# A change to a kernel

A Trainium2 kernel in raw Bass. Each change is traced through the code before it is run; then its result is given, and at the end why.

## The inputs

From the reference program:

~~~python
kernel_name = 'mk_flamingo_gated_d1_seqx_r4_573a83'
~~~

The reference program's inputs, by name, type and shape:

~~~text
x: float32 [16, 128, 256]
ctx_1024: float32 [16, 128, 256]
g_xattn: float32 [1]
g_ffn: float32 [1]
L0_xattn_Wq: float32 [256, 256]
L0_xattn_bq: float32 [256]
L0_xattn_Wk: float32 [256, 256]
L0_xattn_bk: float32 [256]
L0_xattn_Wv: float32 [256, 256]
L0_xattn_bv: float32 [256]
L0_xattn_Wo: float32 [256, 256]
L0_xattn_bo: float32 [256]
L0_ffn_Wg: float32 [256, 16]
L0_ffn_W1: float32 [16, 256, 512]
L0_ffn_b1: float32 [16, 512]
L0_ffn_W11: float32 [16, 256, 512]
L0_ffn_b11: float32 [16, 512]
L0_ffn_W2: float32 [16, 512, 256]
L0_ffn_b2: float32 [16, 256]
L0_ffn_Ws1: float32 [256, 1024]
L0_ffn_bs1: float32 [1024]
L0_ffn_Ws11: float32 [256, 1024]
L0_ffn_bs11: float32 [1024]
L0_ffn_Ws2: float32 [1024, 256]
L0_ffn_bs2: float32 [256]
~~~

## The kernel

This version passes the check below. Parts that the changes do not touch are left out, as marked.

~~~python
from contextlib import ExitStack
import concourse.bass as bass
from concourse import mybir
P = 128
F32 = mybir.dt.float32
F32R = mybir.dt.float32r
I32 = mybir.dt.int32
U32 = mybir.dt.uint32
ALU = mybir.AluOpType
ACT = mybir.ActivationFunctionType
AX = mybir.AxisListType
TILES = 16
D = 256
DC = D // P
CTX = 128
NH = 16
DH = D // NH
# ... lines 18 to 21 left out
E = 16
HID = 512
HC = HID // P
SHID = 1024
SC = SHID // P
HALVES = SHID // HID
EPS = 1e-5
SCALE = DH ** -0.5
PAIRS = TILES // 2
UNITS = 4
TOKENS = TILES * P
TOPK = 2
BLOCKS = (TOPK * TOKENS + E * (P - 1)) // P
ROWS = BLOCKS * P
XBUFS = 4
AHEAD = 6
LOOPED = (BLOCKS - 1 - AHEAD) // 4 * 4
ITEMS = E + 2
USLOTS = 2
WSLOTS = 3
UCOLS = 2 * DC * HID
DCOLS = HC * D
BCOLS = 2 * HID + D
# ... lines 45 to 50 stand in the diff
C_IE = C_HM + HG
C_IB = C_IE + E
C_IT = C_IB + BLOCKS
CONSTS = C_IT + TILES
B_Q, B_K, B_V, B_S1, B_S11 = 0, DC, 2 * DC, 3 * DC, 3 * DC + SC
BIASES = 3 * DC + 2 * SC
def flamingo_layer(nc, x, ctx_t, attn_w, col_bias, bo, g_xattn, g_ffn, w_gate, up_w, down_w, expert_bias,
                   bs2, consts, out):
    es = ExitStack()
    with es:
        def sb(name, shape, dt=F32):
            return es.enter_context(nc.sbuf_tensor(name, shape, dt))
        def sem(name):
            return es.enter_context(nc.semaphore(name))
        sorted_x = nc.dram_tensor("sorted_x", (ROWS, D), F32, kind="Internal").ap()
        sorted_y = nc.dram_tensor("sorted_y", (ROWS, D), F32, kind="Internal").ap()
        big = es.enter_context(nc.psum_tensor("big", [P, 2, 2, 512], F32))
        mid = es.enter_context(nc.psum_tensor("mid", [P, 2, 512], F32))
        work = es.enter_context(nc.psum_tensor("work", [P, 512], F32))
        last = es.enter_context(nc.psum_tensor("last", [P, 512], F32))
        zbank = (last, work)
        const = sb("const", [P, CONSTS])
        ident = const[:, C_ID:C_ID + P]
        bias = sb("bias", [P, BIASES])
        tanh_g = sb("tanh_g", [P, 2])
        gates_in = sb("gates_in", [P, 2])
        x_all = sb("x_all", [P, TILES, D])
        xf_all = sb("xf_all", [P, TILES, D])
        xfT_hi = sb("xfT_hi", [P, DC, TOKENS], F32R)
        xfT_lo = sb("xfT_lo", [P, DC, TOKENS], F32R)
        bs2_bc = sb("bs2_bc", [P, D])
        u_hi = sb("u_hi", [P, USLOTS, UCOLS], F32R)
        u_lo = sb("u_lo", [P, USLOTS, UCOLS], F32R)
        dring = sb("dring", [P, WSLOTS, DCOLS])
        bring = sb("bring", [P, WSLOTS, BCOLS])
        xsT_hi = sb("xsT_hi", [P, 2, D], F32R)
        xsT_lo = sb("xsT_lo", [P, 2, D], F32R)
# ... lines 88 to 111 left out
        wqkvo = part(4 * DC * D).rearrange("p (w c n) -> p w c n", w=4, c=DC)
        vpad = part(2 * UNITS * HG * CW).rearrange("p (s u h c) -> p s u h c", s=2, u=UNITS, h=HG)
        xn = part(2 * D).rearrange("p (b n) -> p b n", b=2)
        xnT = part(DC * 2 * P).rearrange("p (c n) -> p c n", c=DC)
        ctxT = part(DC * 2 * CTX).rearrange("p (c n) -> p c n", c=DC)
        qT = part(DC * 2 * P).rearrange("p (c n) -> p c n", c=DC)
        kT = part(DC * 2 * CTX).rearrange("p (c n) -> p c n", c=DC)
        outT = part(UNITS * P).rearrange("p (u q) -> p u q", u=UNITS)
        bo_bc = part(D)
        bo_g = part(D)
        taken[0] = 0
        gshT = part(2 * HC * 512).rearrange("p (s c n) -> p s c n", s=2, c=HC)
# ... lines 124 to 127 left out
        blocks_at = taken[0]
        hb1 = part(2 * HID).rearrange("p (s n) -> p s n", s=2)
        hb11 = part(2 * HID).rearrange("p (s n) -> p s n", s=2)
        gg = part(2 * HID).rearrange("p (s n) -> p s n", s=2)
        gT = part(2 * HID).rearrange("p (s c n) -> p s c n", s=2, c=HC)
        xs = part(XBUFS * D).rearrange("p (s n) -> p s n", s=XBUFS)
        ysb = part(2 * D).rearrange("p (s n) -> p s n", s=2)
        raw = part(2 * UCOLS).rearrange("p (s n) -> p s n", s=2)
        raw_first = dring[:, 1:WSLOTS, :].rearrange("p s n -> p (s n)")
        yg_a = xf_all[:, :, :].rearrange("p (t k) n -> p t k n", k=TOPK)
        yg_b = arena[:, blocks_at:blocks_at + GATHERS * TOPK * D].rearrange("p (t k n) -> p t k n", t=GATHERS, k=TOPK)
        xfs = sb("xfs", [P, 2, D])
        xfT = sb("xfT", [P, DC, 2 * P])
        wg_pad = sb("wg_pad", [P, DC, P])
        stats = sb("stats", [P, 2, 6])
        mv1 = sb("mv1", [P, 2, 2])
        mv2 = sb("mv2", [P, 2, 2])
        ve1 = sb("ve1", [P, 2])
        ve2 = sb("ve2", [P, 2])
        rs1 = sb("rs1", [P, 2])
        rs2 = sb("rs2", [P, 2])
        mhalf = sb("mhalf", [P, 1])
        carrier = sb("carrier", [P, 1])
        pool_mark = sb("pool_mark", [P, 1])
        head_mask = sb("head_mask", [P, RH])
        nmax = sb("nmax", [P, 2, HG])
        rsum = sb("rsum", [P, 2, HG])
        rinv = sb("rinv", [P, 2, HG])
        gT_ready = sem("gT_ready")
        kT_ready = sem("kT_ready")
        qT_ready = sem("qT_ready")
        xfT_kept = sem("xfT_kept")
        xfT_ps = sem("xfT_ps")
        xfT_ready = sem("xfT_ready")
        xnT_ps = sem("xnT_ps")
        xnT_ready = sem("xnT_ready")
        xsT_ready = sem("xsT_ready")
        const_loaded = sem("const_loaded")
        bias_loaded = sem("bias_loaded")
        x_head_loaded = sem("x_head_loaded")
        x_next_loaded = sem("x_next_loaded")
        x_loaded = sem("x_loaded")
        ctx_loaded = sem("ctx_loaded")
        qk_w_loaded = sem("qk_w_loaded")
# ... lines 172 to 246 left out
        z_ps = sem("z_ps")
        z_taken = sem("z_taken")
# ... lines 249 to 255 left out
        combined = sem("combined")
# ... lines 257 to 261 left out
        def _(sp):
# ... lines 263 to 266 left out
            sp.dma_start(bias[:, :], col_bias).then_inc(bias_loaded, 16)
# ... lines 268 to 277 left out
            def load_down(i):
                done = w_odd if i % 2 else w_even
                sp.dma_start(dring[:, i % WSLOTS, :], down_w[i]).then_inc(done, 16)
                if 0 < i <= E:
                    sp.dma_start(bring[:, i % WSLOTS, :], expert_bias[i - 1].partition_broadcast(P)).then_inc(done, 16)
            sp.wait_ge(exps_done, 1)
            sp.wait_ge(xs_zero, 1)
            for r in range(0, BLOCKS, ZROWS):
                n = min(ZROWS, BLOCKS - r)
                sp.dma_start(sorted_x[r * P:(r + n) * P, :].rearrange("(p t) n -> p t n", p=P),
                             dring[:, :, :].rearrange("p s (t n) -> p (s t) n", n=D)[:, 0:n, :]).then_inc(zeroed, 16)
# ... lines 289 to 297 left out
            with sp.Fori(0, LAST - 1) as j:
# ... lines 299 to 313 left out
            for i in range(3, ITEMS):
# ... lines 315 to 317 left out
                if i == 3:
                    sp.wait_ge(z_ps, TILES)
                else:
                    end = sp.value_load(blk_end[0:1, bass.ds(i - WSLOTS - 1, 1)], min_val=1, max_val=BLOCKS)
# ... lines 322 to 324 left out
        def _(pe):
            mm, tr = nc.tensor.matmul, nc.tensor.transpose
            def project_xnT(j, bank=work):
                pe.wait_ge(xn_ready, 2 * j + 2)
                for b in range(2):
                    for c in range(DC):
                        i = tr(bank[:, (2 * c + b) * P:(2 * c + b + 1) * P], xn[:, b, c * P:(c + 1) * P], ident)
                i.then_inc(xnT_ps, 1)
            def project(w, src, done, bank):
                for m in range(DC):
                    for c in range(DC):
                        i = mm(bank[:, m * 2 * P:(m + 1) * 2 * P], wqkvo[:, w, c, m * P:(m + 1) * P], src[:, c, :],
                               start=(c == 0), stop=(c == DC - 1))
# ... lines 338 to 344 left out
            def project_v(j, bank=work):
                for b in range(2):
                    for c in range(DC):
                        i = mm(bank[:, b * D:(b + 1) * D], ctxT[:, c, b * CTX:(b + 1) * CTX], wqkvo[:, 2, c, :],
                               start=(c == 0), stop=(c == DC - 1))
                i.then_inc(v_ps, 1)
            def scores(j, u):
                b, m = divmod(u, 2)
# ... lines 353 to 356 left out
                if not (isinstance(n, int) and n < 2):
                    pe.wait_ge(exps_done, n - 1)
                for r in range(RT):
                    strip = slice(r * P // RT, (r + 1) * P // RT)
                    i = mm(big[:, u % 2, r, :], qT[strip, m, b * P:(b + 1) * P],
                           kblk[strip, u % 2, :, :].rearrange("p h k -> p (h k)"), start=True, stop=True)
                i.then_inc(scores_ready, 1)
            def transpose_probs(j, u):
                n = 4 * j + u
                pe.wait_ge(probs_ready, n + 1)
                for g in range(2):
                    if not (isinstance(n, int) and n < 1):
# ... lines 369 to 372 left out
            def weigh_values(j, u, slot):
                n = 4 * j + u
                pe.wait_ge(v_copied, j + 1)
                if not (isinstance(n, int) and n < 1):
                    pe.wait_ge(heads_copied, n)
                pe.wait_ge(pt_copied, 2 * n + 2)
                for half in range(2):
                    for s in range(P // CW):
                        h = 2 * s + half
                        i = mm(last[s * CW:(s + 1) * CW, 0:P], vpad[:, slot, u, h, :], pT[:, h // 4, h % 4, :],
                               start=(half == 0), stop=(half == 1))
                i.then_inc(av_ready, 1)
            def project_out(j, b):
                pe.wait_ge(heads_copied, 4 * j + 2 * b + 2)
                for m in range(DC):
                    i = mm(work[:, 0:D], outT[:, 2 * b + m, :], wqkvo[:, 3, m, :], start=(m == 0), stop=(m == DC - 1))
                i.then_inc(o_ps, 1)
            def transpose_xf(j):
                pe.wait_ge(xf_ready, 2 * j + 2)
                for b in range(2):
                    for c in range(DC):
                        i = tr(work[:, (2 * c + b) * P:(2 * c + b + 1) * P], xfs[:, b, c * P:(c + 1) * P], ident)
                i.then_inc(xfT_ps, 1)
            def router(j):
                pe.wait_ge(xfT_ready, j + 1)
                for b in range(2):
                    for c in range(DC):
                        i = mm(work[:, b * P:(b + 1) * P], xfT[:, c, b * P:(b + 1) * P], wg_pad[:, c, :],
                               start=(c == 0), stop=(c == DC - 1))
                i.then_inc(lg_ps, 1)
            def pair(j, slot, ahead, ahead2, behind):
                for u in range(UNITS):
# ... lines 405 to 408 left out
                    if behind and u == 0:
                        pe.wait_ge(lg_taken, j - 1) if not isinstance(j, int) or j > 1 else pe.wait_ge(xnT_ready, j + 2)
# ... lines 411 to 433 left out
                        router(j - 1)
                    weigh_values(j, u, slot)
            pe.wait_ge(const_loaded, 16)
            project_xnT(0, mid[:, 0, :])
            pe.wait_ge(qk_w_loaded, 16)
            project_k(0)
            project_q(0, last)
            pe.wait_ge(vo_w_loaded, 16)
            project_v(0, mid[:, 1, :])
            scores(0, 0)
            pe.wait_ge(kT_ready, 1)
            project_xnT(1)
            scores(0, 1)
            pe.wait_ge(v_copied, 1)
            pe.wait_ge(wg_loaded, 16)
            pair(0, 0, True, True, False)
            pair(1, 1, True, True, True)
            with pe.Fori(1, LAST // 2) as i:
                for q in range(2):
# ... lines 453 to 466 stand in the diff
                        w_hi, w_lo = u_hi[:, slot, o:o + P], u_lo[:, slot, o:o + P]
                        mm(big[:, c % 2, w, :], w_hi, x_hi[k], start=(k == 0), stop=False)
# ... lines 469 to 517 stand in the diff
                pe.wait_ge(xs_loaded[q], 4 * (b - q) + 16)
                if not (isinstance(b, int) and b < 1):
                    pe.wait_ge(xsT_ready, b)
                for c in range(DC):
                    i = tr(work[:, c * P:(c + 1) * P], xs[:, q, c * P:(c + 1) * P], ident)
                i.then_inc(xs_ps, 1)
            def up(b, p):
                item = item_of(b)
                slot = pe.snap(item % USLOTS)
                pe.wait_ge(split_done, pe.snap(item + 1))
                pe.wait_ge(w_even, pe.snap(32 * (item // 2) + 32))
                pe.wait_ge(w_odd, pe.snap(32 * ((item + 1) // 2)))
                pe.wait_ge(xsT_ready, b + 1)
                if not (isinstance(b, int) and b < 2):
                    pe.wait_ge(h_taken, b - 1)
                for w in range(2):
                    for k in range(DC):
                        o = (w * DC + k) * HID
                        x_hi, x_lo = xsT_hi[:, p, k * P:(k + 1) * P], xsT_lo[:, p, k * P:(k + 1) * P]
                        mm(big[:, p, w, :], x_hi, u_hi[:, slot, o:o + HID], start=(k == 0), stop=False)
                        mm(big[:, p, w, :], x_hi, u_lo[:, slot, o:o + HID], start=False, stop=False)
                        i = mm(big[:, p, w, :], x_lo, u_hi[:, slot, o:o + HID], start=False, stop=(k == DC - 1))
                i.then_inc(up_ps, 1)
            def transpose_hidden(b, p):
                pe.wait_ge(g_ready, b + 1)
                if not (isinstance(b, int) and b < 1):
                    pe.wait_ge(gT_ready, b)
                for c in range(HC):
                    i = tr(mid[:, 0, c * P:(c + 1) * P], gg[:, p, c * P:(c + 1) * P], ident)
                i.then_inc(gt_ps, 1)
            def down(b, p):
                slot = pe.snap(item_of(b) % WSLOTS)
                pe.wait_ge(gT_ready, b + 1)
                if not (isinstance(b, int) and b < 1):
                    pe.wait_ge(y_ready, b)
                for c in range(HC):
                    i = mm(mid[:, 1, 0:D], gT[:, p, c, :], dring[:, slot, c * D:(c + 1) * D], start=(c == 0), stop=(c == HC - 1))
# ... lines 555 to 561 stand in the diff
                    up(n + 1, 1 - p)
                if rows:
                    transpose_rows(n + 3, (q + 3) % XBUFS)
# ... lines 565 to 576 stand in the diff
            transpose_hidden(0, 0)
            for n in range(1, 5):
                slot(n, n % XBUFS, True, True)
            with pe.Fori(1, LOOPED // 4) as i:
                for q in range(1, 5):
                    slot(4 * i + q, q % XBUFS, True, True)
            for n in range(LOOPED + 1, BLOCKS - 1):
# ... lines 584 to 601 stand in the diff
            nc.scalar.activation(tanh_g[:, :], gates_in[:, :], ACT.Tanh).then_inc(tanh_ready, 1)
            def exps(j, u):
                n = 4 * j + u
                act.wait_ge(negmax_ready, n + 1)
                if not (isinstance(n, int) and n < 2):
                    act.wait_ge(pt_ready, 2 * n - 2)
                for h in range(HG):
                    i = nc.scalar.activation(probs[:, u % 2, h, :], big[:, u % 2, h // 4, (h % 4) * CTX:(h % 4 + 1) * CTX],
                                             ACT.Exp, bias=nmax[:, u % 2, h:h + 1], accum_out=rsum[:, u % 2, h:h + 1])
                i.then_inc(exps_done, 1)
            def copy_probs(j, u):
                n = 4 * j + u
                if not (isinstance(n, int) and n < 1):
                    act.wait_ge(av_ready, n)
                for g in range(2):
                    act.wait_ge(pt_ready, 2 * n + g + 1)
                    nc.scalar.activation(pT[:, g, :, :].rearrange("p h q -> p (h q)"), mid[:, g, :], ACT.Copy) \
                        .then_inc(pt_copied, 1)
            def copy_heads(j, u):
                n = 4 * j + u
                act.wait_ge(av_ready, n + 1)
                nc.scalar.activation(outT[:, u, :], last[:, 0:P], ACT.Identity, bias=bias[:, B_V + u % 2:B_V + u % 2 + 1]) \
# ... lines 624 to 639 left out
            exps(0, 0)
            exps(0, 1)
            pair(0, True, True)
            with act.Fori(1, LAST - 1) as j:
                pair(j, True, True)
            pair(LAST - 1, True, False)
            pair(LAST, False, False)
            def shared_silu(s, c):
                n = HC * s + c
                o = B_S1 + HC * (s // (TILES // GROUP)) + c
                act.wait_ge(sh_ps, n + 1)
                if n >= 2:
                    act.wait_ge(gsh_ready, n - 1)
                nc.scalar.activation(sil[:, c % 2, :], big[:, c % 2, 0, :], ACT.Silu, bias=bias[:, o:o + 1]) \
                    .then_inc(silu_ready, 1)
            for s in range(4):
                for c in range(HC):
                    shared_silu(s, c)
            act.wait_ge(gate_exp_in, 1)
            nc.scalar.activation(gtmp[:, 1, :], gtmp[:, 0, :], ACT.Exp).then_inc(gate_exp, 1)
# ... lines 660 to 666 stand in the diff
            def copy_hidden(b, p):
                act.wait_ge(gt_ps, b + 1)
                if not (isinstance(b, int) and b < 2):
                    act.wait_ge(down_ps, b - 1)
                nc.scalar.activation(gT[:, p, :, :].rearrange("p c n -> p (c n)"), mid[:, 0, :], ACT.Copy).then_inc(gT_ready, 1)
            def load_rows(b, q):
                act.wait_ge(xs_ps, b - XBUFS + 1)
                act.dma_start(xs[:, q, :], sorted_x[bass.ds(b * P, P), :]).then_inc(xs_loaded[q], 16)
            def store_rows(b, p):
                act.wait_ge(y_ready, b + 1)
                act.dma_start(sorted_y[bass.ds(b * P, P), :], ysb[:, p, :]).then_inc(y_st_odd if p else y_st_even, 16)
            def slot(n, q, rows, store, ahead):
                if rows:
                    load_rows(n + AHEAD, (q + AHEAD) % XBUFS)
                if ahead:
                    silu(n + 1, 1 - q % 2)
                copy_hidden(n, q % 2)
                if store:
                    store_rows(n - 2, q % 2)
            act.wait_ge(scattered, 16 * TILES * TOPK)
            load_rows(4, 0)
            load_rows(5, 1)
            silu(0, 0)
            load_rows(6, 2)
            silu(1, 1)
            copy_hidden(0, 0)
            for n in range(1, 5):
                slot(n, n % XBUFS, True, n > 1, True)
            with act.Fori(1, LOOPED // 4) as i:
                for q in range(1, 5):
                    slot(4 * i + q, q % XBUFS, True, True, True)
            for n in range(LOOPED + 1, BLOCKS):
                slot(n, n % XBUFS, n + AHEAD < BLOCKS, True, n + 1 < BLOCKS)
            for b in range(BLOCKS - 2, BLOCKS):
                store_rows(b, b % 2)
            for s in range(4, 8):
                for c in range(HC):
# ... lines 704 to 710 stand in the diff
        def _(dve):
            v = nc.vector
            links = [0, 0]
            base = [0]
            def link(ins):
                links[0] += 1
# ... lines 717 to 723 stand in the diff
                carry()
                link(v.bn_aggr(mv[:, b, :], stats[:, b, :]))
                v.tensor_scalar(ve[:, b:b + 1], mv[:, b, 1:2], EPS, None, ALU.add).then_inc(done, 1)
            def ln1_stats(j, b):
                norm_var(x_all[:, 2 * j + b, :], mv1, ve1, b, ln1_var)
            def ln1_apply(j, b):
                dve.wait_ge(ln1_rstd, 2 * j + b + 1)
                if not (isinstance(j, int) and j < 1):
                    dve.wait_ge(xnT_ps, j)
                v.tensor_scalar(xn[:, b, :], x_all[:, 2 * j + b, :], mv1[:, b, 0:1], rs1[:, b:b + 1],
                                ALU.subtract, ALU.mult).then_inc(xn_ready, 1)
            def add_attention(j, b):
                n = 2 * j + b
                dve.wait_ge(o_ps, n + 1)
                dve.wait_ge(x_biased, j + 1)
                v.scalar_tensor_tensor(out=x_all[:, n, :], in0=work[:, 0:D], scalar=tanh_g[:, 0:1], in1=x_all[:, n, :],
                                       op0=ALU.mult, op1=ALU.add).then_inc(o_taken, 1)
                dve.wait_ge(o_taken, n + 1)
                norm_var(x_all[:, n, :], mv2, ve2, b, ln2_var)
            def ln2_apply(j, b):
                n = 2 * j + b
                dve.wait_ge(ln2_rstd, n + 1)
                if not (isinstance(j, int) and j < 1):
# ... lines 747 to 749 left out
            def row_max(j, u):
                n = 4 * j + u
                dve.wait_ge(scores_ready, n + 1)
                v.reduce_max(nmax[:, u % 2, :], big[:, u % 2, :, :].rearrange("p a (h k) -> p (a h) k", k=CTX), AX.X,
                             negate=True).then_inc(negmax_ready, 1)
            def row_inv(j, u):
                n = 4 * j + u
                dve.wait_ge(exps_done, n + 1)
                if not (isinstance(n, int) and n < 2):
                    dve.wait_ge(probs_ready, n - 1)
                v.reciprocal(rinv[:, u % 2, :], rsum[:, u % 2, :]).then_inc(rinv_ready, 1)
            def copy_xnT(j, bank=work):
                dve.wait_ge(xnT_ps, j + 1)
                if not (isinstance(j, int) and j < 1):
                    dve.wait_ge(q_ps, j)
                v.tensor_copy(xnT.rearrange("p c n -> p (c n)"), bank[:, :]).then_inc(xnT_ready, 1)
            def copy_k(j):
                dve.wait_ge(k_ps, j + 1)
                if not (isinstance(j, int) and j < 1):
                    dve.wait_ge(kblk_ready, 4 * j)
                for m in range(DC):
                    i = v.tensor_scalar(kT[:, m, :], work[:, m * 2 * P:(m + 1) * 2 * P], bias[:, B_K + m:B_K + m + 1], None, ALU.add)
                i.then_inc(kT_ready, 1)
            def copy_q(j, bank=work):
                dve.wait_ge(q_ps, j + 1)
                if not (isinstance(j, int) and j < 1):
                    dve.wait_ge(scores_ready, 4 * j)
                for m in range(DC):
                    i = v.tensor_scalar(qT[:, m, :], bank[:, m * 2 * P:(m + 1) * 2 * P], bias[:, B_Q + m:B_Q + m + 1], SCALE,
                                        ALU.add, ALU.mult)
                i.then_inc(qT_ready, 1)
            def copy_v(j, slot, bank=work):
                dve.wait_ge(v_ps, j + 1)
                if not (isinstance(j, int) and j < 2):
# ... lines 784 to 786 left out
            def copy_xfT(j):
                dve.wait_ge(xfT_ps, j + 1)
                if not (isinstance(j, int) and j < 1):
# ... lines 790 to 796 left out
            def choose(j):
# ... lines 798 to 806 left out
                v.tensor_copy(top2[:, :, bass.ds(2 * j, 2)], top8[:, :, 0:TOPK].rearrange("p b k -> p k b"))
                link(v.tensor_copy(idxf[:, :, :], idx8[:, :, 0:TOPK].rearrange("p b k -> p k b")))
                link(v.tensor_tensor(chosen[:, :, bass.ds(2 * j, 2), :],
                                     const[:, C_IE:C_IE + E].unsqueeze(1).unsqueeze(1).to_broadcast([P, TOPK, 2, E]),
                                     idxf[:, :, :].unsqueeze(3).to_broadcast([P, TOPK, 2, E]), ALU.is_equal))
            def pair(j, slot, ahead, behind, ahead2):
                for u in range(UNITS):
# ... lines 814 to 819 left out
                    elif ahead:
                        row_inv(j + 1, 0)
                    if behind and u < 2:
                        add_attention(j - 1, u)
                    if ahead2 and u < 2:
                        ln1_stats(j + 2, u)
                    if ahead and u < 2:
                        (copy_k, copy_q)[u](j + 1)
                    if behind and u < 2:
                        ln2_apply(j - 1, u)
                    if ahead and u == 2:
                        copy_v(j + 1, 1 - slot)
                    if ahead2 and u == 2:
                        for b in range(2):
                            ln1_apply(j + 2, b)
                    if behind and u == 2:
                        copy_xfT(j - 1)
                    if ahead2 and u == 3:
                        copy_xnT(j + 2)
                    if behind and u == 3:
                        choose_copy(j - 1)
                        choose(j - 1)
            v.memset(mhalf[:, :], -0.5).then_inc(half_ready, 1)
            v.memset(wg_pad[:, :, :], 0.0).then_inc(wg_zero, 1)
            v.memset(vpad, 0.0).then_inc(vpad_zero, 1)
            dve.wait_ge(x_head_loaded, 16)
            for b in range(2):
                ln1_stats(0, b)
            for b in range(2):
                ln1_apply(0, b)
            copy_xnT(0, mid[:, 0, :])
            dve.wait_ge(x_next_loaded, 16)
            for b in range(2):
                ln1_stats(1, b)
            dve.wait_ge(bias_loaded, 16)
            copy_k(0)
            copy_q(0, last)
            dve.wait_ge(vpad_zero, 1)
            copy_v(0, 0, mid[:, 1, :])
            for b in range(2):
                ln1_apply(1, b)
            copy_xnT(1)
            row_max(0, 0)
            row_max(0, 1)
# ... lines 864 to 869 left out
            LINKS = 2 * (2 * 2 + 2 * 2 + 4)
            with dve.Fori(1, LAST // 2) as i:
                base[0] = (i - 1) * LINKS
                for q in range(2):
                    pair(2 * i + q, q, True, True, True)
            assert links[0] - before == LINKS, links[0] - before
            base[0] = (LAST // 2 - 2) * LINKS
            pair(LAST - 1, 0, True, True, False)
            pair(LAST, 1, False, True, False)
            def copy_rows(b, p):
                dve.wait_ge(xs_ps, b + 1)
                if not (isinstance(b, int) and b < 2):
                    dve.wait_ge(up_ps, b - 1)
                v.tensor_copy(xsT_hi[:, p, :], work[:, 0:D]).then_inc(rows_hi, 1)
                dve.wait_ge(rows_hi, b + 1)
                v.tensor_tensor(xsT_lo[:, p, :], work[:, 0:D], xsT_hi[:, p, :], ALU.subtract).then_inc(xsT_ready, 1)
            def shared_hidden(s, chunks):
                for c in chunks:
                    n = HC * s + c
# ... lines 889 to 896 stand in the diff
                for t in tiles:
# ... lines 898 to 908 stand in the diff
                shared_hidden(0, [b])
            copy_xfT(LAST)
            shared_hidden(0, [2])
            choose_copy(LAST)
            choose(LAST)
            def r3(i):
                return rt[:, i, :].rearrange("p (t e) -> p t e", t=TILES)
            ins = v.tensor_tensor(r3(0), chosen[:, 0, :, :], chosen[:, 1, :, :], ALU.add)
            ins.then_inc(onehots_ready, 1)
            v.tensor_tensor(gtmp[:, 0, :], top2[:, 1, :], top2[:, 0, :], ALU.subtract).then_inc(gate_exp_in, 1)
            shared_hidden(0, [3])
            dve.wait_ge(rank_ps, 1)
            link(v.tensor_copy(rt[:, 1, :], mid[:, 1, 0:TILES * E]))
            cur, nxt, step = 1, 2, 1
            while step < TILES:
                v.tensor_copy(r3(nxt)[:, 0:step, :], r3(cur)[:, 0:step, :])
                link(v.tensor_tensor(r3(nxt)[:, step:, :], r3(cur)[:, step:, :], r3(cur)[:, :TILES - step, :], ALU.add))
                cur, nxt = nxt, 3 if nxt == 2 else 2
                step *= 2
# ... lines 928 to 940 left out
                step *= 2
            ends = cnt[:, c_cur, :]
            v.tensor_copy(blk_end[:, :], ends)
            link(v.tensor_tensor(blk_cmp[:, :, :], ends.unsqueeze(1).to_broadcast([P, BLOCKS, E]),
                                 const[:, C_IB:C_IB + BLOCKS].unsqueeze(2).to_broadcast([P, BLOCKS, E]), ALU.is_le))
            link(v.tensor_reduce(blk_f[:, :], blk_cmp[:, :, :], AX.X, ALU.add))
            v.tensor_scalar(blk_item[:, :], blk_f[:, :], float(E - 1), 1.0, ALU.min, ALU.add).then_inc(table_ready, 1)
            shared_hidden(1, [1])
            link(v.tensor_tensor(cnt[:, 5, :], ends, cnt[:, 0, :], ALU.subtract))
            link(v.tensor_tensor(r3(other), r3(cur), r3(1), ALU.subtract))
            link(v.scalar_tensor_tensor(out=r3(cur), in0=cnt[:, 5, :].unsqueeze(1).to_broadcast([P, TILES, E]), scalar=float(P),
                                        in1=r3(other), op0=ALU.mult, op1=ALU.add))
            ins = v.tensor_tensor(r3(other), r3(cur), mid[:, 0, 0:TILES * E].rearrange("p (t e) -> p t e", t=TILES), ALU.add)
            ins.then_inc(rank_taken, 1)
            dve.wait_ge(rank_taken, 1)
            for k in range(TOPK):
                link(v.tensor_tensor(r3(0), chosen[:, k, :, :], r3(other), ALU.mult))
                link(v.tensor_reduce(pos_f[:, k, :], r3(0), AX.X, ALU.add))
            v.tensor_copy(pos[:, :, :], pos_f[:, :, :]).then_inc(pos_ready, 1)
# ... lines 960 to 969 stand in the diff
            dve.wait_ge(gate_exp, 1)
            link(v.tensor_scalar(gtmp[:, 2, :], gtmp[:, 1, :], 1.0, None, ALU.add))
            link(v.reciprocal(gtmp[:, 0, :], gtmp[:, 2, :]))
            link(v.tensor_scalar(gate[:, 0, :], gtmp[:, 0, :], tanh_g[:, 1:2], None, ALU.mult))
            v.tensor_tensor(gate[:, 1, :], gate[:, 0, :], gtmp[:, 1, :], ALU.mult).then_inc(gates_ready, 1)
            def slot_of(b):
                item = dve.value_load(blk_item[0:1, bass.ds(b, 1)], min_val=1, max_val=E)
                return dve.snap(item % WSLOTS)
            def add_biases(b, p):
                slot = slot_of(b)
                dve.wait_ge(up_ps, b + 1)
                if not (isinstance(b, int) and b < 2):
                    dve.wait_ge(s_ready, b - 1)
                    dve.wait_ge(g_ready, b - 1)
                v.tensor_tensor(hb1[:, p, :], big[:, p, 0, :], bring[:, slot, 0:HID], ALU.add).then_inc(h1_ready, 1)
                v.tensor_tensor(hb11[:, p, :], big[:, p, 1, :], bring[:, slot, HID:2 * HID], ALU.add).then_inc(h_taken, 1)
            def hidden(b, p):
                dve.wait_ge(s_ready, b + 1)
                dve.wait_ge(h_taken, b + 1)
                if not (isinstance(b, int) and b < 2):
                    dve.wait_ge(gt_ps, b - 1)
                v.tensor_tensor(gg[:, p, :], last[:, :], hb11[:, p, :], ALU.mult).then_inc(g_ready, 1)
            def add_out_bias(b, p):
                slot = slot_of(b)
                dve.wait_ge(down_ps, b + 1)
                if not (isinstance(b, int) and b < 2):
                    dve.wait_ge(y_st_odd if p else y_st_even, 8 * (b - p))
                v.tensor_tensor(ysb[:, p, :], mid[:, 1, 0:D], bring[:, slot, 2 * HID:BCOLS], ALU.add).then_inc(y_ready, 1)
# ... lines 998 to 1008 left out
            add_shared(3, range(1, GROUP))
            copy_rows(2, 0)
            hidden(0, 0)
            add_biases(1, 1)
            copy_rows(3, 1)
            hidden(1, 1)
            for n in range(1, 5):
                slot(n, n % XBUFS, True, True)
            with dve.Fori(1, LOOPED // 4) as i:
                for q in range(1, 5):
                    slot(4 * i + q, q % XBUFS, True, True)
            for n in range(LOOPED + 1, BLOCKS):
                slot(n, n % XBUFS, n + 3 < BLOCKS, n + 1 < BLOCKS)
            add_out_bias(BLOCKS - 1, (BLOCKS - 1) % 2)
            def combine(t):
                n, yg = t % GATHERS, yg_b if t >= GATHERS else yg_a
                dve.wait_ge(gathered[t // GROUP], 32 * GROUP)
                link(v.scalar_tensor_tensor(out=x_all[:, t, :], in0=yg[:, n, 0, :], scalar=gate[:, 0, t:t + 1], in1=x_all[:, t, :],
                                            op0=ALU.mult, op1=ALU.add))
                v.scalar_tensor_tensor(out=x_all[:, t, :], in0=yg[:, n, 1, :], scalar=gate[:, 1, t:t + 1], in1=x_all[:, t, :],
                                       op0=ALU.mult, op1=ALU.add).then_inc(combined, 1)
# ... lines 1030 to 1047 stand in the diff
            g = nc.gpsimd
            def rstd1(j, b):
                pool.wait_ge(ln1_var, 2 * j + b + 1)
                if not (isinstance(j, int) and j < 1):
                    pool.wait_ge(xn_ready, 2 * j)
                g.tensor_tensor(rs1[:, b:b + 1], ve1[:, b:b + 1], mhalf[:, :], ALU.pow).then_inc(ln1_rstd, 1)
            def rstd2(j, b):
                pool.wait_ge(ln2_var, 2 * j + b + 1)
                if not (isinstance(j, int) and j < 1):
                    pool.wait_ge(xf_ready, 2 * j)
                g.tensor_tensor(rs2[:, b:b + 1], ve2[:, b:b + 1], mhalf[:, :], ALU.pow).then_inc(ln2_rstd, 1)
            def spread_keys(j, u):
                b, m = divmod(u, 2)
                n = 4 * j + u
                if u == 0:
                    pool.wait_ge(kT_ready, j + 1)
                if not (isinstance(n, int) and n < 2):
                    pool.wait_ge(scores_ready, n - 1)
                g.tensor_tensor(kblk[:, u % 2, :, :],
                                kT[:, m, b * CTX:(b + 1) * CTX].unsqueeze(1).to_broadcast([P, RH, CTX]),
                                head_mask[:, :].unsqueeze(2).to_broadcast([P, RH, CTX]), ALU.mult) \
                    .then_inc(kblk_ready, 1)
            def bias_x(j):
                pool.wait_ge(xn_ready, 2 * j + 2)
                rows = x_all[:, bass.ds(2 * j, 2), :]
                g.tensor_tensor(rows, rows, bo_g.unsqueeze(1).to_broadcast([P, 2, D]), ALU.add).then_inc(x_biased, 1)
# ... lines 1074 to 1078 left out
            def keep_xfT(j):
                pool.wait_ge(xfT_ready, j + 1)
                part = bass.ds(2 * P * j, 2 * P)
                g.tensor_tensor(xfT_hi[:, :, part], xfT[:, :, :], const[:, C_ONE:C_ONE + 1].unsqueeze(2).to_broadcast([P, DC, 2 * P]),
                                ALU.mult).then_inc(xfT_hi_kept, 1)
                pool.wait_ge(xfT_hi_kept, j + 1)
                g.tensor_tensor(xfT_lo[:, :, part], xfT[:, :, :], xfT_hi[:, :, part], ALU.subtract).then_inc(xfT_kept, 1)
            def split(before, source, slot, part, parts):
                n = bass.ds(part * (UCOLS // parts), UCOLS // parts)
# ... lines 1088 to 1090 left out
                if isinstance(part, int) and part == parts - 1:
# ... lines 1092 to 1118 left out
            g.memset(dring[:, :, :], 0.0).then_inc(xs_zero, 1)
# ... lines 1120 to 1131 left out
            g.tensor_tensor(bo_g, bo_bc, tanh_g[:, 0:1].to_broadcast([P, D]), ALU.mult).then_inc(bo_ready, 1)
# ... lines 1133 to 1136 left out
            with pool.Fori(2, LAST - 2) as j:
# ... lines 1138 to 1145 left out
            pool.wait_ge(xf_kept, 16 * TILES)
            pool.wait_ge(zeroed, 16 * ZDMAS)
            for t in range(TILES):
                for k in range(TOPK):
                    g.indirect_dma_start(out=sorted_x, out_offset=bass.IndirectOffsetOnAxis(ap=pos[:, k, t:t + 1], axis=0),
                                         in_=xf_all[:, t, :], in_offset=None).then_inc(scattered, 16)
            pool.wait_ge(raw_even, 16)
            pool.wait_ge(sh_ps, HC * TILES // GROUP)
            split(PIECES + UNITS, raw[:, 0, :], 0, 0, 1)
            pool.wait_ge(table_ready, 1)
            def split_expert(i, slot):
                pool.wait_ge(raw_odd if slot else raw_even, 8 * i + (8 if slot else 0))
                end = pool.value_load(blk_end[0:1, bass.ds(i - USLOTS - 1, 1)], min_val=1, max_val=BLOCKS)
                pool.wait_ge(up_ps, end)
                g.tensor_tensor(pool_mark[:, :], mhalf[:, :], mhalf[:, :], ALU.mult)
                split(PIECES + UNITS + i - 2, raw[:, slot, :], slot, 0, 1)
            with pool.Fori(0, (E - 2) // 2) as i:
                split_expert(2 * i + 3, 1)
                split_expert(2 * i + 4, 0)
            split_expert(ITEMS - 1, 1)
# ... lines 1166 to 1172 stand in the diff
            pool.wait_ge(y_st_even, 16 * ((BLOCKS + 1) // 2))
            pool.wait_ge(y_st_odd, 16 * (BLOCKS // 2))
            for t in range(TILES):
                yg = yg_b if t >= GATHERS else yg_a
                for k in range(TOPK):
                    g.indirect_dma_start(out=yg[:, t % GATHERS, k, :], out_offset=None, in_=sorted_y,
                                         in_offset=bass.IndirectOffsetOnAxis(ap=pos[:, k, t:t + 1], axis=0)) \
                        .then_inc(gathered[t // GROUP], 16)
def kernel(x, ctx_1024, g_xattn, g_ffn, L0_xattn_Wq, L0_xattn_bq, L0_xattn_Wk, L0_xattn_bk, L0_xattn_Wv, L0_xattn_bv,
           L0_xattn_Wo, L0_xattn_bo, L0_ffn_Wg, L0_ffn_W1, L0_ffn_b1, L0_ffn_W11, L0_ffn_b11, L0_ffn_W2, L0_ffn_b2,
           L0_ffn_Ws1, L0_ffn_bs1, L0_ffn_Ws11, L0_ffn_bs11, L0_ffn_Ws2, L0_ffn_bs2):
    import numpy as np
    import concourse.bacc as bacc
    from concourse.bass_utils import run_bass_kernel_spmd
    def rows(w):
        w = np.asarray(w)
        return w.reshape(w.shape[0] // P, P, w.shape[1]).transpose(1, 0, 2)
    def cols(v):
        return np.asarray(v).reshape(-1, P).T
    attn_w = np.stack([rows(np.asarray(w).T) for w in (L0_xattn_Wq, L0_xattn_Wk, L0_xattn_Wv, L0_xattn_Wo)], axis=1)
# ... lines 1193 to 1212 left out
    ins = {
        "x": np.asarray(x).transpose(1, 0, 2),
        "ctx_t": np.asarray(ctx_1024).reshape(PAIRS, 2 * CTX, DC, P).transpose(0, 3, 2, 1),
# ... lines 1216 to 1225 left out
    args.append(nc.dram_tensor("out_dram", (P, TILES, D), F32, kind="ExternalOutput").ap())
# ... lines 1227 to 1229 left out
~~~

## The check

Each version is built for the chip and then run in the instruction-level simulator with its race detector on. The run must end, and the outputs must be finite and agree with the reference within bounds. A version can fail by a data race, a semaphore race, a deadlock, NaN or inf, wrong values, a read of memory that it has not written, or a refusal by the build. The simulator fills memory that was never written with NaN and refuses most reads of bytes that still belong to an earlier tile.

## Change 1, to the kernel above

~~~diff
--- before.py
+++ after.py
@@ -45,6 +45,8 @@
 ZROWS = WSLOTS * DCOLS // D
 ZDMAS = -(-BLOCKS // ZROWS)
 GROUP = 4
+SGROUPS = TILES // GROUP
+ZBANKS = 2
 PIECES = UNITS * (PAIRS - 4)
 GATHERS = 8
 C_ID, C_TRI, C_ONE, C_HM = 0, P, 2 * P, 3 * P
@@ -453,14 +455,13 @@
                     pair(2 * i + q, q, True, True, True)
             pair(LAST - 1, 0, True, False, True)
             pair(LAST, 1, False, False, True)
-            def shared_up(s, c):
-                h, g = divmod(s, TILES // GROUP)
+            def shared_up(s, g, h, c):
                 n = HC * s + c
-                if n >= 2:
+                if not (isinstance(n, int) and n < 2):
                     pe.wait_ge(gsh_ready, n - 1)
                 slot = (ITEMS - 1) % USLOTS if h else 0
-                x_hi = [xfT_hi[:, k, GROUP * P * g:GROUP * P * (g + 1)] for k in range(DC)]
-                x_lo = [xfT_lo[:, k, GROUP * P * g:GROUP * P * (g + 1)] for k in range(DC)]
+                x_hi = [xfT_hi[:, k, bass.ds(GROUP * P * g, GROUP * P)] for k in range(DC)]
+                x_lo = [xfT_lo[:, k, bass.ds(GROUP * P * g, GROUP * P)] for k in range(DC)]
                 for w in range(2):
                     for k in range(DC):
                         o = (w * DC + k) * HID + c * P
@@ -469,49 +470,47 @@
                         mm(big[:, c % 2, w, :], w_hi, x_lo[k], start=False, stop=False)
                         i = mm(big[:, c % 2, w, :], w_lo, x_hi[k], start=False, stop=(k == DC - 1))
                 i.then_inc(sh_ps, 1)
-            def shared_ups(s):
-                for c in range(HC):
-                    shared_up(s, c)
-            def shared_down(s, tiles=range(GROUP)):
-                slot = (ITEMS - 1) % WSLOTS if s >= TILES // GROUP else 0
+            def shared_down(s, h, tiles=range(GROUP)):
+                p = 1 if isinstance(s, int) and s == 0 else 0
+                slot = (ITEMS - 1) % WSLOTS if h else 0
                 for t in tiles:
-                    n = GROUP * s + t
-                    if n >= 2:
-                        pe.wait_ge(z_taken, n - 1)
+                    pe.wait_ge(z_taken, GROUP * s + t + 1)
                     for c in range(HC):
                         if t == 0:
                             pe.wait_ge(gsh_ready, HC * s + c + 1)
-                        i = mm(zbank[t % 2][:, 0:D], gshT[:, s % 2, c, t * P:(t + 1) * P], dring[:, slot, c * D:(c + 1) * D],
+                        i = mm(zbank[t % 2][:, 0:D], gshT[:, p, c, t * P:(t + 1) * P], dring[:, slot, c * D:(c + 1) * D],
                                start=(c == 0), stop=(c == HC - 1))
                     i.then_inc(z_ps, 1)
+            def shared_groups(first, h):
+                with pe.Fori(first, SGROUPS * (h + 1)) as s:
+                    g = pe.snap(s % SGROUPS)
+                    shared_up(s, g, h, 0)
+                    shared_down(s - 1, h)
+                    for c in range(1, HC):
+                        shared_up(s, g, h, c)
             pe.wait_ge(lg_taken, LAST)
             project_out(LAST, 0)
             pe.wait_ge(split_done, 1)
             pe.wait_ge(xfT_kept, 2)
-            shared_up(0, 0)
+            shared_up(0, 0, 0, 0)
             pe.wait_ge(o_taken, 2 * LAST + 1)
             project_out(LAST, 1)
-            shared_up(0, 1)
+            shared_up(0, 0, 0, 1)
             pe.wait_ge(o_taken, 2 * LAST + 2)
             transpose_xf(LAST)
-            shared_up(0, 2)
+            shared_up(0, 0, 0, 2)
             router(LAST)
-            shared_up(0, 3)
+            shared_up(0, 0, 0, 3)
             pe.wait_ge(onehots_ready, 1)
             mm(mid[:, 0, 0:TILES * E], const[:, C_TRI:C_TRI + P], rt[:, 0, :], start=True, stop=True)
             mm(mid[:, 1, 0:TILES * E], const[:, C_ONE:C_ONE + P], rt[:, 0, :], start=True, stop=True).then_inc(rank_ps, 1)
             pe.wait_ge(xfT_kept, 4)
-            shared_up(1, 0)
-            shared_up(1, 1)
-            shared_up(1, 2)
-            shared_up(1, 3)
+            for c in range(HC):
+                shared_up(1, 1, 0, c)
             pe.wait_ge(w_even, 32)
-            shared_down(0)
+            shared_down(0, 0)
             pe.wait_ge(xfT_kept, PAIRS)
-            shared_ups(2)
-            shared_down(1)
-            shared_ups(3)
-            shared_down(2)
+            shared_groups(2, 0)
             def item_of(b):
                 return pe.value_load(blk_item[0:1, bass.ds(b, 1)], min_val=1, max_val=E)
             def transpose_rows(b, q):
@@ -555,7 +554,7 @@
                 i.then_inc(down_ps, 1)
             pe.wait_ge(table_ready, 1)
             pe.wait_ge(rank_taken, 1)
-            pe.wait_ge(z_taken, 3 * GROUP)
+            pe.wait_ge(z_taken, ZBANKS + 3 * GROUP)
             def slot(n, q, rows, ahead):
                 p = q % 2
                 if ahead:
@@ -565,12 +564,12 @@
                 transpose_hidden(n, p)
                 down(n - 1, 1 - p)
             transpose_rows(0, 0)
-            shared_down(3, range(1))
+            shared_down(3, 0, range(1))
             transpose_rows(1, 1)
             up(0, 0)
             pe.wait_ge(xsT_ready, 2)
-            shared_down(3, range(1, GROUP))
-            pe.wait_ge(z_taken, 4 * GROUP)
+            shared_down(3, 0, range(1, GROUP))
+            pe.wait_ge(z_taken, ZBANKS + 4 * GROUP)
             transpose_rows(2, 2)
             up(1, 1)
             transpose_rows(3, 3)
@@ -584,18 +583,16 @@
                 slot(n, n % XBUFS, n + 3 < BLOCKS, True)
             pe.wait_ge(h_taken, BLOCKS)
             pe.wait_ge(split_done, ITEMS)
-            shared_up(4, 0)
+            shared_up(4, 0, 1, 0)
             transpose_hidden(BLOCKS - 1, (BLOCKS - 1) % 2)
             down(BLOCKS - 2, BLOCKS % 2)
-            shared_up(4, 1)
+            shared_up(4, 0, 1, 1)
             down(BLOCKS - 1, (BLOCKS - 1) % 2)
-            shared_up(4, 2)
-            shared_up(4, 3)
+            shared_up(4, 0, 1, 2)
+            shared_up(4, 0, 1, 3)
             pe.wait_ge(w_odd, 32 * (ITEMS // 2 - 1) + 16)
-            for s in range(5, 8):
-                shared_ups(s)
-                shared_down(s - 1)
-            shared_down(7)
+            shared_groups(5, 1)
+            shared_down(7, 1)
         @block.scalar
         def _(act):
             act.wait_ge(gate_in_loaded, 32)
@@ -660,7 +657,7 @@
             def silu(b, p):
                 act.wait_ge(h1_ready, b + 1)
                 if isinstance(b, int) and b < 1:
-                    act.wait_ge(z_taken, 4 * GROUP - 1)
+                    act.wait_ge(z_taken, ZBANKS + 4 * GROUP - 1)
                 else:
                     act.wait_ge(g_ready, b)
                 nc.scalar.activation(last[:, :], hb1[:, p, :], ACT.Silu).then_inc(s_ready, 1)
@@ -704,7 +701,7 @@
                     shared_silu(s, c)
             for t in range(TILES):
                 act.wait_ge(combined, t + 1)
-                act.wait_ge(z_taken, TILES + t + 1)
+                act.wait_ge(z_taken, ZBANKS + TILES + t + 1)
                 act.dma_start(out[:, t, :], x_all[:, t, :]).then_inc(stored, 16)
             act.wait_ge(stored, 16 * TILES)
         @block.vector
@@ -717,7 +714,7 @@
                 ins.then_inc(dve_step, 1)
                 dve.wait_ge(dve_step, base[0] + links[0])
             def carry():
-                v.memset(carrier[:, :], 0.0)
+                v.memset(carrier[:, :], 0.0).then_inc(z_taken, ZBANKS)
             def norm_var(src, mv, ve, b, done):
                 carry()
                 link(v.bn_stats(stats[:, b, :], src))
@@ -889,8 +886,8 @@
                     o = B_S11 + HC * (s // (TILES // GROUP)) + c
                     dve.wait_ge(silu_ready, n + 1)
                     if s >= 2:
-                        dve.wait_ge(z_ps, GROUP * (s - 1))
-                    v.scalar_tensor_tensor(out=gshT[:, s % 2, c, :], in0=big[:, c % 2, 1, :], scalar=bias[:, o:o + 1],
+                        dve.wait_ge(z_ps, GROUP * s)
+                    v.scalar_tensor_tensor(out=gshT[:, 1 if s == 0 else 0, c, :], in0=big[:, c % 2, 1, :], scalar=bias[:, o:o + 1],
                                            in1=sil[:, c % 2, :], op0=ALU.add, op1=ALU.mult).then_inc(gsh_ready, 1)
             def add_shared(s, tiles=range(GROUP)):
                 h, g = divmod(s, TILES // GROUP)
@@ -898,11 +895,11 @@
                     n = GROUP * s + t
                     tile = GROUP * g + t
                     dve.wait_ge(z_ps, n + 1)
-                    if h > 0 and g > 0:
-                        dve.wait_ge(combined, GATHERS if g == 1 else TILES)
+                    if s == TILES // GROUP * 2 - 1:
+                        dve.wait_ge(combined, TILES)
                     v.scalar_tensor_tensor(out=x_all[:, tile, :], in0=zbank[t % 2][:, 0:D], scalar=tanh_g[:, 1:2],
                                            in1=x_all[:, tile, :], op0=ALU.mult, op1=ALU.add).then_inc(z_taken, 1)
-                    dve.wait_ge(z_taken, n + 1)
+                    dve.wait_ge(z_taken, ZBANKS + n + 1)
             for b in range(2):
                 add_attention(LAST, b)
                 ln2_apply(LAST, b)
@@ -960,10 +957,10 @@
             shared_hidden(1, [2, 3])
             dve.wait_ge(w_even, 32)
             add_shared(0)
+            add_shared(1)
             shared_hidden(2, range(HC))
-            add_shared(1)
+            add_shared(2)
             shared_hidden(3, range(HC))
-            add_shared(2)
             copy_rows(0, 0)
             add_shared(3, range(1))
             copy_rows(1, 1)
@@ -1030,18 +1027,18 @@
             dve.wait_ge(gates_ready, 1)
             dve.wait_ge(bs2_added, TILES // GROUP)
             shared_hidden(4, range(HC))
+            add_shared(4)
             shared_hidden(5, range(HC))
-            add_shared(4)
+            add_shared(5)
             for c in range(HC):
                 shared_hidden(6, [c])
                 combine(2 * c)
                 combine(2 * c + 1)
-            add_shared(5)
+            add_shared(6)
             for c in range(HC):
                 shared_hidden(7, [c])
                 combine(GATHERS + 2 * c)
                 combine(GATHERS + 2 * c + 1)
-            add_shared(6)
             add_shared(7)
         @block.gpsimd
         def _(pool):
@@ -1166,7 +1163,7 @@
             pool.wait_ge(w_even, 32)
             g.tensor_tensor(bs2_bc[:, :], bs2_bc[:, :], tanh_g[:, 1:2].to_broadcast([P, D]), ALU.mult).then_inc(bs2_ready, 1)
             pool.wait_ge(bs2_ready, 1)
-            pool.wait_ge(z_taken, TILES)
+            pool.wait_ge(z_taken, ZBANKS + TILES)
             for t in range(0, TILES, GROUP):
                 rows = x_all[:, t:t + GROUP, :]
                 g.tensor_tensor(rows, rows, bs2_bc[:, :].unsqueeze(1).to_broadcast([P, GROUP, D]), ALU.add).then_inc(bs2_added, 1)
~~~

### Trace

1. The hunks in order.
 - Constants: adds `SGROUPS` = 4 and `ZBANKS` = 2.
 - PE `shared_up(s, g, h, c)`: operands now use `bass.ds` on xfT_hi/xfT_lo; banks big[c%2].
 - PE `shared_down(s, h, tiles)`: gshT half is `p`; wait becomes `z_taken >= GROUP*s + t + 1`; banks last/work.
 - `shared_groups` puts up(s) and down(s-1) in a Fori for s=2..3 and s=5..7.
 - PE, ACT and Pool thresholds on z_taken gain `ZBANKS`.
 - DVE `carry()` gains `.then_inc(z_taken, ZBANKS)`.
 - DVE `shared_hidden`: gshT half changes and the wait becomes `z_ps >= GROUP*s`.
 - DVE `add_shared`: the combined wait is kept only for s=7; its own z_taken wait gains ZBANKS.
 - DVE call order: add_shared follows its hidden group sooner.

2. Constants and new operands. For g=3, `bass.ds(512*3, 512)` ends at 2048 = TOKENS, the former slice. The moving operand has 512 columns and the output is one bank, big[:, c%2, w, :]. `g = s % 4` gives 2,3 in the first loop and 1,2,3 in the second. No shape changed. Closed.

3. gshT halves. The writer uses half 1 for s=0 and half 0 otherwise. The reader gets p=1 only for the integer 0; loop values s-1 are 1,2 and 4,5,6, all half 0; the final `shared_down(7, 1)` is half 0. They agree. Reuse of half 0: hidden(2) waits `z_ps >= 8`, which means down(0) and down(1) have completed; hidden(3) waits 12, hidden(7) waits 28. Closed by `dve.wait_ge(z_ps, GROUP * s)`.

4. Can PE and DVE wait on each other in the new order? PE first trip, s=2: up(2,0) has n=8 and waits gsh_ready 7. Then down(1) waits gsh_ready 8. DVE supplies 8 from hidden(1,[2,3]) before add_shared(0), add_shared(1). Then up(2,1) waits 8, up(2,2) waits 9 and up(2,3) waits 10; DVE is in hidden(2) with z_ps=8. Trip s=3: up(3,0) waits 11; down(2) waits gsh_ready 12, given by the end of hidden(2); add_shared(2) then needs z_ps 12. Second loop, s=5: up(5,0) waits gsh_ready 19, down(4) waits 20, and DVE runs hidden(4) then add_shared(4). Trip s=7: down(6) waits 28, given by hidden(6). No cycle.

5. How much does z_taken hold when the shared phase starts? The new scheme's thresholds assume one credit of 2: for n=0, `z_taken >= 1`; after tile n is taken, the value should be 2+n+1. The credit comes from
 `v.memset(carrier[:, :], 0.0).then_inc(z_taken, ZBANKS)`
 in `carry()`. That function is not called once: `norm_var` calls it twice. The first norm_var, ln1_stats(0, 0), already leaves 4. norm_var runs for ln1 on 16 tiles and for ln2 in add_attention on 16 tiles. That is 32 calls, 64 carries, 128 counts.

6. Could the Fori or a left-out line restart the count? The printed loop sets `base[0]` only for dve_step; z_taken has no such base and its thresholds are absolute. The builder loop contains 8 carries from `norm_var` for each pair in q, emitted and executed each trip. LINKS counts only `link` calls, so the assertion does not notice. No clear is printed. Even with only the prologue's ln1_stats(0,0), (0,1), (1,0), (1,1), z_taken is 16 before any shared tile. By the end of add_attention(LAST, 1) `norm_var` alone has added 128.

7. What do the z_taken waits of `shared_down` do then? The largest threshold there is for s=7, t=3: 32. All thresholds lie under 128, so every one passes with no tile taken. PE, shared_down(0):
 - t=0 writes last, wait 1, passes.
 - t=1 writes work, wait 2, passes.
 - t=2 writes last again, wait 3: it was meant to need DVE's read of tile 0 (2+1). It passes.
 - t=3 writes work, wait 4, passes.

8. Does another edge hold t=2 back? `gsh_ready` is waited only when t == 0 and its values 1..4 come from hidden(0), before add_shared(0). z_ps orders PE before DVE, not the reverse. The preceding PE waits are xfT_kept 4, the up waits (up to gsh_ready 6) and w_even 32; the first two need nothing from add_shared. DVE reads zbank[0] in add_shared(0), after `shared_hidden(1, [2, 3])` and `dve.wait_ge(w_even, 32)`. So a PE write to last and a DVE read of last have no ordering. The Trainium skill's PSUM page says that engines on the same bank and quadrant at once collide and are not arbitrated, and a semaphore must guard the bank. Here the guard is vacuous. The overwrite would also lose tile 0's sum.

9. Entry to the phase: the earlier readers of last and work are ordered by o_taken, onehots_ready and the like; the fault begins at reuse, t=2.

10. Other places with the same cause. `pe.wait_ge(z_taken, ZBANKS + 3 * GROUP)` = 14 and the 18 before transpose_rows(2, 2) pass at once, so behind the 18 work may be overwritten by rows. ACT `silu(0,0)` waits 17 for last: vacuous. Pool waits 18 before bs2 is added to x_all: vacuous, beside DVE's add_shared into the same x_all. DVE's own `z_taken, ZBANKS + n + 1` after each scalar_tensor_tensor no longer waits for it; the Vector page says DRAIN does not make same-engine read-after-write safe. The output DMA for tiles 12..15 waits 31..34 and combined 13..16 only, so it can go before add_shared(7).

11. Would it be classed as a semaphore race? All z_taken increments printed come from DVE instructions, in one in-order queue, with linked instructions between carries. Each threshold is met by a definite early carry, so the wait is deterministic but means the wrong event. The missing order shows on the PSUM bytes instead.

12. Weighing: shapes, gshT halves and the PE/DVE interleave hold up. The over-credited z_taken (at least 128 in place of 2) frees PE to rewrite `last` at s=0, t=2 with nothing ordering it against add_shared(0). This is present on every schedule and is met before the output faults. The forecast is a data race on the z banks; wrong values would follow behind it.

Verdict before the run: it fails with a data race (chance of passing: 3 in 100).

### Result

The version failed with a data race.

~~~text
PsumBankConflict: PSUM bank conflict (core 0): DVE READ(last) and the earlier PE WRITE(last) both use PSUM bank 7, partitions 0-31, and nothing orders them: the earlier instruction is PE instruction #910 and engine DVE is only synchronized with PE instructions through #902.
Prior Instruction I-1487 :  PE Matmult out=[dt.float32@last_set:[[512, 128], [1, 256]]] in=[dt.float32@dring_set+768:[[3072, 128], [1, 256]], dt.float32@arena_set+3840:[[16128, 128], [1, 128]]] start_tensor_calc=False stop_tensor_calc=True tile_size=(128, 128) tile_position=(0, 0)  update:S[z_ps]++1
Current Instruction I-5330 : DVE TensorScalarPtr wait:S[z_ps]>=1 out=[dt.float32@x_all_set:[[4096, 128], [1, 256]]] in=[dt.float32@last_set:[[512, 128], [1, 256]], dt.float32@tanh_g_set+1:[[2, 128], [1, 1]], dt.float32@x_all_set:[[4096, 128], [1, 256]]] op0=AluOpType.mult reverse0=False op1=AluOpType.add reverse1=False apply_transpose=False is_tensor_scalar_addr=False is_scalar_tensor_tensor=True is_tensor_tensor_scan=False negate_second_output=False  update:S[z_taken]++1
~~~

## Trying a fix

Steps 5, 7 and 8 found it: `carry()` repeats the credit. PE matmul #910 is tile 2, writing `last`; DVE's `z_ps>=1` read of tile 0 knows PE only through #902. One executed credit of `ZBANKS` restores this guard and those of step 10.

~~~diff
--- before.py
+++ after.py
@@ -715,5 +715,5 @@
                 dve.wait_ge(dve_step, base[0] + links[0])
             def carry():
-                v.memset(carrier[:, :], 0.0).then_inc(z_taken, ZBANKS)
+                v.memset(carrier[:, :], 0.0)
             def norm_var(src, mv, ve, b, done):
                 carry()
@@ -840,4 +840,6 @@
             v.memset(wg_pad[:, :, :], 0.0).then_inc(wg_zero, 1)
             v.memset(vpad, 0.0).then_inc(vpad_zero, 1)
+            v.memset(carrier[:, :], 0.0).then_inc(z_taken, ZBANKS)
+            dve.wait_ge(z_taken, ZBANKS)
             dve.wait_ge(x_head_loaded, 16)
             for b in range(2):
~~~

The count is now 2 plus tiles taken. PE's tile 2 waits for 3, hence for DVE's read of tile 0, and every shifted threshold regains its event. The added wait orders the credit's memset of `carrier` before the memset of `carrier` in the first `carry()` and cannot deadlock. The remaining risk is a hidden fault in the new loops, the swapped gshT halves or the moved x_all additions; their printed waits trace without a cycle. Chance of passing: 90 in 100.

The patched version passed the check.

The run confirms that one credit of `ZBANKS` clears the conflict, and the check found no second fault; the patched version was not run on a chip. It cures the fault and keeps the loops, the gshT halves and the moved additions. `dve.wait_ge(z_taken, ZBANKS)` makes the DVE prologue wait for one memset; that wait was not tested alone. Another DVE instruction that is executed once, ahead of `add_shared(0)`, could carry the credit.

## Why change 1 failed

The deciding rule, from the message and from the Trainium skill's PSUM page, is that two engines on one bank and quadrant need an ordering. Before the change, `pe.wait_ge(z_taken, n - 1)` gave it: the count started at 0 and rose only with tiles taken. The skill's page says that the chip does not arbitrate and that colliding reads return wrong data, so a chip is exposed to harm; not run.

The trace in hindsight. The forecast of the trace was right. Step 5 decided it by multiplying the credit by the calls of `norm_var`; steps 7 and 8 carried it to `last` at t=2.

Step 10 overstates the Pool case. Its wait for 18 is vacuous, but before it the last `split_expert` waits on `up_ps` for `blk_end[14]`. Expert 15 can hold at most 2048 of the 4096 rows, so that is at least 16 blocks, and `up(2)` already needs `copy_rows(2, 0)`, which DVE issues after `add_shared(3, range(1, GROUP))`.

The 128 of steps 5 to 7 includes `pair(0)` and `pair(1)` on DVE, whose calls are left out. The printed calls still give 16 + 64 + 8 + 8 + 8 = 104 from `norm_var` alone, above 32. Both totals take `LAST` as `PAIRS - 1` = 7; its line is left out.

The result agrees with step 11, which expected the missing order to show on the PSUM bytes; the run stopped at that first fault. The failing run stopped before it could show step 10's further vacuous waits (14, 17, 18, 31 to 34, and DVE's own). The patched version has the same thresholds over a true credit of 2, so they bind there.

To carry over. When a change adds an initial credit to a semaphore with absolute thresholds, multiply the increment by every call of the helper that carries it, loops included, and compare the total with the credit that the thresholds assume. Any excess lets a wait pass that many counts early; an excess that reaches the largest threshold makes every wait vacuous.
